# A change to a kernel

A Trainium2 kernel in Tile. Each change is traced through the code before it is run; then its result is given, and at the end why.

## The inputs

The reference program's inputs, by name, type and shape:

~~~text
x: float32 [384, 1024]
src: int32 [12672]
dst: int32 [12672]
edge_type_5: int32 [12672]
edge_type_6: int32 [12672]
L0_gnn_edge_type_weights: float32 [4]
L0_gnn_wq: float32 [1024, 1024]
L0_gnn_bq: float32 [1024]
L0_gnn_wk: float32 [1024, 1024]
L0_gnn_bk: float32 [1024]
L0_gnn_wv: float32 [1024, 1024]
L0_gnn_bv: float32 [1024]
L0_gnn_wiq: float32 [1024, 1024]
L0_gnn_biq: float32 [1024]
L0_gnn_wik: float32 [1024, 1024]
L0_gnn_bik: float32 [1024]
L0_gnn_wiv: float32 [1024, 1024]
L0_gnn_biv: float32 [1024]
L0_gnn_wo: float32 [1024, 1024]
L0_gnn_bo: float32 [1024]
L1_gnn_w_in: float32 [1024, 768]
L1_gnn_b_in: float32 [768]
L1_gnn_basis: float32 [2, 4, 768, 768]
L1_gnn_comp: float32 [2, 6, 4]
L1_gnn_root: float32 [2, 768, 768]
L1_gnn_conv_bias: float32 [2, 768]
L1_gnn_bn_gamma: float32 [2, 768]
L1_gnn_bn_beta: float32 [2, 768]
L1_gnn_w_out: float32 [768, 1024]
L1_gnn_b_out: float32 [1024]
L1_gnn_ln_gamma: float32 [1024]
L1_gnn_ln_beta: float32 [1024]
~~~

## The kernel

This version passes the check below. Parts that the changes do not touch are left out, as marked.

~~~python
import math
from contextlib import ExitStack
import numpy as np
import concourse.bass as bass
import concourse.tile as tile
from concourse import mybir
from concourse._compat import with_exitstack
F32 = mybir.dt.float32
F16 = mybir.dt.float16
BF16 = mybir.dt.bfloat16
I32 = mybir.dt.int32
AF = mybir.ActivationFunctionType
ALU = mybir.AluOpType
P = 128
N = 384
NT = N // P
E = 12672
EC = E // P
D = 1024
KD = D // P
H = 16
HD = D // H
DC = 768
KC = DC // P
HC = DC // 2
HN = N // 2
R = 6
B = 4
L = 2
LN_EPS = 1e-5
BN_EPS = 1e-5
NEG = -1e30
MT = 4
PER = 27
PAD = MT * PER
PIECES = (0, 3, 6, 9, 12, 15, 18, 21, 24, PER)
MCELLS, ACELLS = N * N, N * R * N
BQ, BK, BV, BIQ, BIK, BIV, B_IN, CB, GAM, BET, NCOL = 0, 8, 16, 24, 32, 40, 48, 54, 66, 78, 90
R_BO, R_BOUT, R_LNG, R_LNB = range(4)
@with_exitstack
def gnn_kernel(ctx: ExitStack, tc: tile.TileContext, out, x, edges, chunks, cols, rows, small,
               wq, wk, wv, wiq, wik, wiv, wo, w_in, basis, root, w_out):
    nc = tc.nc
    PSUM = bass.MemoryType.PSUM
    ctx.enter_context(tc.manual_schedule(engines={mybir.EngineType.PE, mybir.EngineType.Pool, mybir.EngineType.SP,
                                                  mybir.EngineType.DVE}))
    const = ctx.enter_context(tc.tile_pool(name="const", bufs=1))
    wpool = ctx.enter_context(tc.tile_pool(name="wpool", bufs=5))
    keep = ctx.enter_context(tc.tile_pool(name="keep", bufs=1))
    tiny = ctx.enter_context(tc.tile_pool(name="tiny", bufs=4))
    tables = ctx.enter_context(tc.tile_pool(name="tables", bufs=1, space=bass.MemoryType.DRAM))
    psum = ctx.enter_context(tc.tile_pool(name="psum", bufs=1, space=PSUM))
    ring = list(range(8))
    def bank(i, name):
        return psum.tile([P, 512], F32, tag=f"bank{i}", name=name)
    def next_bank(name, among=range(8)):
        i = next(i for i in ring if i in among)
        ring.remove(i)
        ring.append(i)
        return bank(i, name)
    def wload(src, name):
        w = wpool.tile([P, *src.shape[1:]], F32, tag="w", name=name)
        nc.sync.dma_start(w, src)
        return w
    turn = [0]
    def evacuate(dst, src, bias=None, relu=False):
        turn[0] ^= 1
        if turn[0]:
            if relu:
                nc.scalar.activation(dst, src, AF.Relu, bias=0.0 if bias is None else bias)
            elif bias is not None:
                nc.scalar.activation(dst, src, AF.Identity, bias=bias)
            else:
                nc.scalar.copy(dst, src)
        elif relu:
            if bias is None:
                nc.vector.tensor_scalar(dst, src, 0.0, None, ALU.max)
            else:
                nc.vector.tensor_scalar(dst, src, bias, 0.0, ALU.add, ALU.max)
        elif bias is not None:
            nc.vector.tensor_scalar(dst, src, bias, None, ALU.add)
        else:
            nc.vector.tensor_copy(dst, src)
    x_sb = keep.tile([P, NT, D], F32, name="x_sb")
    for t in range(NT):
        nc.sync.dma_start(x_sb[:, t, :], x[t * P:(t + 1) * P, :])
    cols_sb = const.tile([P, NCOL], F32, name="cols_sb")
    nc.scalar.dma_start(cols_sb, cols)
    small_sb = const.tile([P, 52], F32, name="small_sb")
    jp = const.tile([P, P], I32, name="jp")
    nc.gpsimd.iota(jp, pattern=[[1, P]], base=0, channel_multiplier=-1)
    ident = const.tile([P, P], F32, name="ident")
    nc.vector.tensor_scalar(ident, jp, 0.0, None, ALU.is_equal)
    ones = const.tile([P, P], F32, name="ones")
    nc.gpsimd.memset(ones, 1.0)
    hT = keep.tile([P, KD, N], F32, tag="hT", name="hT")
    mask8 = keep.tile([P, NT, N], F32, tag="mask8", name="mask8")
    def row_sums(src, n=2):
        st = tiny.tile([P, 4, 6], F32, tag="st", name="st")[:, :n, :]
        for j in range(n):
            nc.vector.bn_stats(st[:, j, :], src(j))
        return st
    def row_spread(st):
        mv = tiny.tile([P, 2], F32, tag="mv", name="mv")
        nc.vector.bn_aggr(mv, st.rearrange("p a b -> p (a b)"))
        sd = tiny.tile([P, 1], F32, tag="sd", name="sd")
        nc.vector.tensor_scalar(sd, mv[:, 1:2], LN_EPS, None, ALU.add)
        nc.scalar.activation(sd, sd, AF.Sqrt)
        return mv, sd
    def spread_of_x(t):
        return row_spread(row_sums(lambda j: x_sb[:, t, j * 512:(j + 1) * 512]))
    def norm(t, h, mv, sd, parts=1):
        nc.vector.reciprocal(sd, sd)
        for cs in np.split(np.arange(D), parts):
            cs = slice(cs[0], cs[-1] + 1)
            nc.vector.tensor_scalar(h[:, cs], x_sb[:, t, cs], mv[:, 0:1], sd, ALU.subtract, ALU.mult)
    def relu_T(dst, t, h, turns=(None, None)):
        for k in range(0, KD, 4):
            ps = next_bank("ps_h")
            for j in range(4):
                nc.tensor.transpose(ps[:, j * P:(j + 1) * P], h[:, (k + j) * P:(k + j + 1) * P], ident)
            if turns[k // 4] is not None:
                turn[0] = turns[k // 4]
            evacuate(dst[:, k:k + 4, t * P:(t + 1) * P], ps.rearrange("p (k n) -> p k n", k=4), relu=True)
    mtab = [tables.tile([MCELLS + P, 1], F32, name=f"mtab{i}") for i in range(MT)]
    atab = [tables.tile([ACELLS + P, 1], F32, name=f"atab{i}") for i in range(2)]
    keys_d = tables.tile([PAD, P], I32, name="keys_d")
    def edge_steps(ep):
        nat = ep.tile([EC, 3, P], I32, name="nat")
        nc.sync.dma_start(nat, chunks)
        edges_i = ep.tile([P, 4, EC], I32, name="edges_i")
        nc.sync.dma_start(edges_i, edges)
        none = ep.tile([P, NT * N], F32, tag="V1", name="none")
        nc.gpsimd.memset(none, 8.0 * NEG)
        zero = ep.tile([P, NT * N], F32, tag="V2", name="zero")
        nc.gpsimd.memset(zero, 0.0)
        yield
        cell_n = ep.tile([EC, P], F32, name="cell_n")
        nc.vector.scalar_tensor_tensor(cell_n, nat[:, 0, :], float(N), nat[:, 1, :], ALU.mult, ALU.add)
        keys_n = ep.tile([EC, P], I32, name="keys_n")
        nc.vector.scalar_tensor_tensor(keys_n, cell_n, 8.0, nat[:, 2, :], ALU.mult, ALU.add)
        nc.gpsimd.dma_start(keys_d[:EC], keys_n)
        own = ep.tile([P, 2, PAD], F32, name="own")
        sr = ep.tile([P, EC], F32, name="sr")
        key = ep.tile([P, EC], F32, name="key")
        nc.vector.scalar_tensor_tensor(own[:, 0, :EC], edges_i[:, 0, :], float(N), edges_i[:, 1, :], ALU.mult, ALU.add)
        nc.vector.scalar_tensor_tensor(key, own[:, 0, :EC], 8.0, edges_i[:, 3, :], ALU.mult, ALU.add)
        nc.vector.scalar_tensor_tensor(sr, edges_i[:, 0, :], float(R), edges_i[:, 3, :], ALU.mult, ALU.add)
        nc.vector.scalar_tensor_tensor(own[:, 1, :EC], sr, float(N), edges_i[:, 1, :], ALU.mult, ALU.add)
        part = ep.tile([P, 1], F32, name="part")
        nc.vector.tensor_scalar(part, jp[:, 0:1], -1.0, None, ALU.mult)
        away = ep.tile([P, 2, PAD], F32, name="away")
        for i, n in ((0, MCELLS), (1, ACELLS)):
            nc.vector.tensor_scalar(away[:, i, :EC], own[:, i, :EC], part, -1.0, ALU.subtract, ALU.mult)
            nc.vector.tensor_scalar(away[:, i, :EC], away[:, i, :EC], float(n), None, ALU.add)
        later = ep.tile([P, P], F32, name="later")
        nc.vector.tensor_scalar(later, jp, 0.0, None, ALU.is_gt)
        weigh = ep.tile([P, P], F32, name="weigh")
        nc.vector.tensor_scalar(weigh, later, 1023.0, 1.0, ALU.mult, ALU.add)
        nc.sync.dma_start(small_sb, small.to_broadcast([P, 52]))
        for i in range(MT):
            nc.sync.dma_start(mtab[i][:MCELLS, :].rearrange("(p f) o -> p (f o)", p=P), none)
        sp = ep.tile([P, 3, 4], F32, name="sp")
        nc.vector.scalar_tensor_tensor(sp[:, 0, :], small_sb[:, 0:4], -1.0, small_sb[:, 0:4], ALU.mult, ALU.min)
        nc.scalar.activation(sp[:, 0, :], sp[:, 0, :], AF.Exp)
        nc.vector.tensor_scalar(sp[:, 0, :], sp[:, 0, :], 1.0, None, ALU.add)
        nc.scalar.activation(sp[:, 0, :], sp[:, 0, :], AF.Ln)
        nc.vector.scalar_tensor_tensor(sp[:, 1, :], small_sb[:, 0:4], 0.0, sp[:, 0, :], ALU.max, ALU.add)
        nc.vector.tensor_scalar(sp[:, 2, :], sp[:, 1, :], 8.0, None, ALU.mult)
        code = ep.tile([P, EC], I32, name="code")
        nc.vector.tensor_scalar(code, edges_i[:, 2, :], 3.0, None, ALU.add)
        nc.vector.tensor_scalar(code, code, 3, None, ALU.bitwise_and)
        pick = ep.tile([P, EC], F32, name="pick")
        m_val = const.tile([P, EC], F32, name="m_val")
        nc.vector.tensor_scalar(m_val, code, 0.0, sp[:, 2, 0:1], ALU.is_equal, ALU.mult)
        for k in range(1, 4):
            nc.vector.tensor_scalar(pick, code, float(k), sp[:, 2, k:k + 1], ALU.is_equal, ALU.mult)
            nc.vector.tensor_tensor(m_val, m_val, pick, ALU.add)
        count = const.tile([P, 2, PAD], F32, name="count")
        at = const.tile([P, 2, PAD], I32, name="at")
        def tables_in(r):
            return MT if r < EC - (MT - 1) * PER else MT - 1
        def find_cells(p):
            r0, r1 = PIECES[p:p + 2]
            nt = tables_in(r0)
            keys, cells = [ep.tile([P, MT * 3, P], I32, tag=tag, name=tag, bufs=bufs)[:, :nt * (r1 - r0)]
                           for tag, bufs in (("keys", 3), ("cells", 1))]
            nc.sync.dma_start(keys.rearrange("p (j c) n -> p j (c n)", j=nt),
                              keys_d.rearrange("(j c) n -> j (c n)", j=MT)[None, :nt, r0 * P:r1 * P]
                              .to_broadcast([P, nt, (r1 - r0) * P]))
            nc.vector.tensor_scalar(cells, keys, 3, None, ALU.logical_shift_right)
            def rounds(v):
                return v.rearrange("p (j c) -> p j c", j=MT)[:, :nt, r0:r1]
            def find(i, row, mine, times, least):
                for n in range(nt * (r1 - r0)):
                    c = n // (r1 - r0) * PER + r0 + n % (r1 - r0)
                    same = ep.tile([P, P], F32, tag="same", name="same", bufs=2)
                    nc.vector.scalar_tensor_tensor(same, row[:, n, :], mine[:, c:c + 1], times,
                                                   ALU.is_equal, ALU.mult, accum_out=count[:, i, c:c + 1])
                off = ep.tile([P, MT, 3], F32, tag="off", name="off", bufs=2)[:, :nt, :]
                nc.vector.scalar_tensor_tensor(off, rounds(count[:, i, :]), least, rounds(away[:, i, :]),
                                               ALU.is_ge, ALU.mult)
                nc.vector.tensor_tensor(rounds(at[:, i, :]), off, rounds(own[:, i, :]), ALU.add)
            find(0, cells, own[:, 0, :], later, 1.0)
            return lambda: find(1, keys, key, weigh, 1024.0)
        def put_mask(c):
            nc.gpsimd.indirect_dma_start(mtab[c // PER][:, :], bass.IndirectOffsetOnAxis(at[:, 0, c:c + 1], 0),
                                         m_val[:, c:c + 1], None)
        def put_count():
            i, c = next(counts)
            nc.gpsimd.indirect_dma_start(atab[0 if i < 9 else i % 2][:, :],
                                         bass.IndirectOffsetOnAxis(at[:, 1, c:c + 1], 0),
                                         count[:, 1, c:c + 1], None, compute_op=ALU.add)
        def clear(i, r):
            nc.sync.dma_start(atab[i][:ACELLS, :].rearrange("(r p f) o -> r p (f o)", p=P, r=R)[r], zero)
        counts = enumerate(j * PER + r for r in range(PER) for j in range(tables_in(r)))
        def put_rounds(p):
            for r in range(*PIECES[p:p + 2]):
                for j in range(tables_in(r)):
                    put_mask(j * PER + r)
                for _ in range(r // 14):
                    put_count()
        rest = [find_cells(p) for p in range(3)]
        put_rounds(0)
        put_rounds(1)
        for find_more in rest:
            find_more()
        for step in range(2, 18):
            yield
            for i in {5: (0,), 6: (1,), 7: (2, 3), 8: (4, 5)}.get(step, (step - 4,) if 10 <= step < 16 else ()):
                clear(i // R, i % R)
            if step in (6, 8, 10, 12, 14, 16):
                find_cells(step // 2)()
            for p in {3: (2,), 9: (3,), 10: (4,), 11: (5,), 16: (6, 7), 17: (8,)}.get(step, ()):
                put_rounds(p)
        yield
        for i in range(EC - 13):
            put_count()
            if i == 1:
                V = [mask8] + [ep.tile([P, NT, N], F32, tag=f"V{j}", name=f"V{j}") for j in range(1, MT)]
                for v, tab in zip(V, mtab):
                    nc.gpsimd.dma_start(v, tab[:MCELLS, :].rearrange("(t p d) o -> p t (d o)", p=P, t=NT))
                for v in V[1:]:
                    given = ep.tile([P, NT, N], F32, tag="given", name="given")
                    nc.vector.tensor_scalar(given, v, 4.0 * NEG, None, ALU.is_gt)
                    nc.vector.copy_predicated(mask8, given.bitcast(I32), v)
                for n in range(NT):
                    blk = mask8[:, n, n * P:(n + 1) * P]
                    bare = ep.tile([P, P], F32, tag="bare", name="bare", bufs=2)
                    nc.vector.scalar_tensor_tensor(bare, blk, 4.0 * NEG, ident, ALU.is_lt, ALU.mult)
                    nc.vector.copy_predicated(blk, bare.bitcast(I32), sp[:, 2, 3:4].to_broadcast([P, P]))
    A = None
    def mix(l, r, At, bs=range(B)):
        for b in bs:
            w = small_sb[:, 4 + (l * R + r) * B + b:][:, :1]
            if r == 0:
                nc.scalar.activation(At[:, b], A[:, r], AF.Identity, scale=w)
            else:
                nc.vector.scalar_tensor_tensor(At[:, b], A[:, r], w, At[:, b], ALU.mult, ALU.add)
    sums = {}
    def add_up(r):
        sums[r] = late.tile([P, N], F32, tag="sum", name="sum", bufs=2)
        nc.gpsimd.tensor_tensor(sums[r], A[:, r, 0, :], A[:, r, 1, :], ALU.add)
        nc.gpsimd.tensor_tensor(sums[r], sums[r], A[:, r, 2, :], ALU.add)
    def add_tables(tab, *rs):
        for r in rs:
            nc.gpsimd.dma_start(A[:, r], tab[r], accum_op=ALU.add)
    def share(r):
        ps = next_bank("ps_cnt", ring[1:])
        nc.tensor.matmul(ps[:, :N], ones, sums[r], start=True, stop=True)
        rn = late.tile([P, N], F32, tag="rn", name="rn", bufs=2)
        nc.vector.tensor_scalar(rn, ps[:, :N], 1.0, None, ALU.max)
        nc.vector.reciprocal(rn, rn)
        nc.gpsimd.tensor_tensor(A[:, r], A[:, r], rn[:, None, :].to_broadcast([P, NT, N]), ALU.mult)
        if r + 2 < R:
            add_up(r + 2)
    with ExitStack() as inner:
        ap = inner.enter_context(tc.tile_pool(name="attn", bufs=2))
        def act_tile(name):
            return ap.tile([P, KD, N], F32, tag="T", name=name, bufs=4)
        def quarter(X, i, j):
            return X[:, i * 4:i * 4 + 4, j * HN:(j + 1) * HN]
        def node_sum(T, i, X, dst):
            a, b = {1: (quarter(X, 0, 1), quarter(X, 0, 0)), 2: (quarter(X, 1, 1), T.get(1)),
                    3: (quarter(X, 1, 1), quarter(X, 0, 1)), 4: (quarter(X, 1, 0), T.get(2))}[i]
            nc.vector.tensor_tensor(dst, a, b, ALU.subtract)
            T[i] = dst
        def output_sums(a, S):
            for i, x, y, op in ((0, a[1][0], a[1][1], ALU.add), (1, S[:, 0], a[0][0], ALU.subtract),
                                (2, a[0][0], a[1][0], ALU.subtract), (3, a[0][1], S[:, 1], ALU.subtract)):
                nc.vector.tensor_tensor(S[:, i], x, y, op)
            return S
        def multiply(ps, a, b, start=False):
            for k in range(4):
                nc.tensor.matmul(ps, a[:, k, :], b[:, k, :], start=start and k == 0, stop=(k == 3),
                                 skip_group_check=not start)
        def open_banks(name):
            pb, pc, pa = [next_bank(name)[:, :HN] for _ in range(3)]
            return pa, pb, pc
        def project(w, src, bias, name, on_part=None):
            dst = act_tile(name)
            for part in range(4):
                wt_ = wload(w[part], f"w_{name}")
                ps = [next_bank(f"ps_{name}") for _ in range(2)]
                cuts = (slice(0, HN), slice(HN, N)) if src is hT and part == 0 else (slice(0, N),)
                for c in cuts:
                    for o in range(2):
                        for k in range(KD):
                            nc.tensor.matmul(ps[o][:, c], wt_[:, k, o * P:(o + 1) * P], src[:, k, c],
                                             start=(k == 0 and c.start == 0), stop=(k == KD - 1 and c.stop == N),
                                             skip_group_check=True)
                for o in range(2):
                    oc = part * 2 + o
                    nc.scalar.activation(dst[:, oc, :], ps[o][:, :N], AF.Identity,
                                         bias=cols_sb[:, bias + oc:bias + oc + 1])
                if on_part:
                    on_part(part)
                fill(1)
            return dst
        def fill(n):
            for _ in range(n):
                if next(steps, "end") == "end":
                    break
        boB = ap.tile([P, D], F32, name="boB", bufs=1)
        with tc.tile_pool(name="edge", bufs=1, side="right") as ep:
            xn = ap.tile([P, NT, D], F32, tag="T", name="xn", bufs=4)
            with tc.manual_schedule(engines={mybir.EngineType.Activation}):
                def norm_on_act(t, mv, sd):
                    nc.vector.reciprocal(sd, sd)
                    off = tiny.tile([P, 1], F32, tag="off1", name="off1")
                    nc.vector.scalar_tensor_tensor(off, mv[:, 0:1], -1.0, sd, ALU.mult, ALU.mult)
                    nc.scalar.activation(xn[:, t, :], x_sb[:, t, :], AF.Identity, bias=off, scale=sd)
                half = lambda t: lambda j: x_sb[:, t, j * 512:(j + 1) * 512]
                ms0 = row_spread(row_sums(half(0)))
                st1 = row_sums(half(1))
                norm_on_act(0, *ms0)
                ms1 = row_spread(st1)
                st2 = row_sums(half(2))
                norm_on_act(1, *ms1)
                ms2 = row_spread(st2)
                relu_T(hT, 0, xn[:, 0, :], (0, 0))
                norm(2, xn[:, 2, :], *ms2, parts=2)
                relu_T(hT, 1, xn[:, 1, :], (1, 0))
                relu_T(hT, 2, xn[:, 2, :], (1, 0))
            steps = edge_steps(ep)
            q = project(wq, hT, BQ, "q")
            T = {}
            def sum_tile(i):
                return ep.tile([P, 4, HN], F32, tag=f"T{i}", name="T")
            plan = [(*i, part) for i in (("k", wk, BK), ("k2", wik, BIK), ("v", wv, BV)) for part in range(4)]
            loaded, S = [], []
            def prepare():
                name, w, _, part = plan[len(loaded)]
                wt_ = wload(w[part], f"w_{name}")
                loaded.append([[wt_[:, i * 4:i * 4 + 4, o * P:(o + 1) * P] for i in range(2)] for o in range(2)])
                S.append(output_sums(loaded[-1], ep.tile([P, 4, 4, P], F32, tag="S", name="S", bufs=2)))
            def at_the_end(part):
                if part == 3:
                    for i in (1, 2, 3, 4):
                        node_sum(T, i, hT, sum_tile(i))
                    prepare()
            q2 = project(wiq, q, BIQ, "q2", at_the_end)
            ctx.enter_context(tc.manual_schedule(engines={mybir.EngineType.Activation}))
            made = {}
            rest = lambda: None
            for n, (name, w, bias, part) in enumerate(plan):
                src = made["k"] if name == "k2" else hT
                if part == 0:
                    dst = made[name] = act_tile(name)
                if n + 1 < len(plan):
                    prepare()
                if n == 2:
                    nc.sync.dma_start(boB, rows[R_BO:R_BO + 1, :].to_broadcast([P, D]))
                if n < 10:
                    fill(1)
                a, s = loaded[n], S[n]
                pa, pb, pc = open_banks(f"ps_{name}")
                quads = [[dst[:, 2 * part + o, j * HN:(j + 1) * HN] for j in range(2)] for o in range(2)]
                bs = [cols_sb[:, bias + 2 * part + o:][:, :1] for o in range(2)]
                multiply(pa, a[0][0], quarter(src, 0, 0), True)
                multiply(pc, s[:, 0], T[1], True)
                nc.scalar.activation(quads[0][0], pa, AF.Identity, bias=bs[0])
                nc.scalar.activation(quads[1][1], pc, AF.Identity, bias=bs[1])
                rest()
                multiply(pa, s[:, 1], T[2])
                nc.scalar.activation(quads[0][1], pa, AF.Identity, bias=bs[0])
                multiply(pb, a[0][1], quarter(src, 1, 0), True)
                nc.vector.tensor_tensor(quads[0][0], quads[0][0], pb, ALU.add)
                ends = part == 3 and name != "v"
                follow = dst if name == "k" else hT
                if ends:
                    node_sum(T, 1, follow, sum_tile(1))
                multiply(pa, s[:, 2], T[3])
                nc.vector.tensor_tensor(quads[1][1], quads[1][1], pa, ALU.add)
                multiply(pc, s[:, 3], quarter(src, 1, 1))
                nc.vector.tensor_tensor(quads[0][1], quads[0][1], pc, ALU.add)
                if ends:
                    node_sum(T, 2, follow, sum_tile(2))
                    node_sum(T, 3, follow, sum_tile(3))
                def rest(pa=pa, a=a, t=T[4], out=quads[1][0], b=bs[1], follow=follow if ends else None):
                    multiply(pa, a[1][1], t)
                    nc.scalar.activation(out, pa, AF.Identity, bias=b)
                    if follow is not None:
                        node_sum(T, 4, follow, sum_tile(4))
                if name == "v" and part < NT:
                    nc.vector.tensor_tensor(x_sb[:, part, :], x_sb[:, part, :], boB, ALU.add)
            rest()
            k2, v = made["k2"], made["v"]
            v2 = ap.tile([P, NT, D], F32, tag="T", name="v2", bufs=4)
            def second_v(half, t, w):
                ps = next_bank("ps_v2", (4, 5, 6, 7))
                for k in range(KD):
                    nc.tensor.matmul(ps, v[:, k, t * P:(t + 1) * P], w[k // 4][:, k % 4, :],
                                     start=(k == 0), stop=(k == KD - 1))
                return lambda: nc.scalar.copy(v2[:, t, half * 512:(half + 1) * 512], ps)
            for half in range(2):
                w = [wload(wiv[half, j], "w_v2") for j in range(2)]
                for t in range(NT - 2 * half):
                    second_v(half, t, w)()
            fill(1000)
        late = ctx.enter_context(tc.tile_pool(name="late", bufs=1, side="right"))
        soft_stack = ExitStack()
        soft = soft_stack.enter_context(tc.tile_pool(name="soft", bufs=1, side="right"))
        At = late.tile([P, B, NT, N], F32, name="At")
        A = late.tile([P, R, NT, N], F32, tag="A", name="A")
        prA = keep.tile([P, KD, N], F32, tag="hT", name="prA")
        prB = soft.tile([P, KD, N], F32, name="prB")
# ... lines 428 to 430 left out
        STEPS = (H // 2) * NT
        def pair(g):
            return g // NT, g % NT
        def probs(g):
            i = g % 8
            return (prA if i < 4 else prB)[:, 2 * (i % 4):2 * (i % 4) + 2, :]
        score = {}
        def scores(g):
            hc, t = pair(g)
            score[g] = [bank(g % 2 * 2 + j, "ps_s") for j in range(2)]
            for j in range(2):
                ho = slice(j * HD, (j + 1) * HD)
                nc.tensor.matmul(score[g][j][:, :N], q2[ho, hc, t * P:(t + 1) * P], k2[ho, hc, :],
                                 start=True, stop=True)
        total = {}
        def exponents(g):
            t = g % NT
            total[g] = tiny.tile([P, 2], F32, tag="total", name="total")
            tops = tiny.tile([P, 2], F32, tag="top", name="top")
            s = []
            for j, ps in enumerate(score.pop(g)):
                s.append(soft.tile([P, N], F32, tag="s", name="s", bufs=4))
                nc.vector.tensor_tensor_reduce(s[j], ps[:, :N], mask8[:, t, :], -scale, 3.0e38,
                                               ALU.add, ALU.min, tops[:, j:j + 1])
            for j in range(2):
                nc.scalar.activation(probs(g)[:, j, :], s[j], AF.Exp, bias=tops[:, j:j + 1], scale=-1.0,
                                     accum_out=total[g][:, j:j + 1])
        def normalise(g):
            inv = tiny.tile([P, 2], F32, tag="inv", name="inv")
            nc.vector.reciprocal(inv, total.pop(g))
            for j in range(2):
                nc.vector.tensor_scalar(probs(g)[:, j, :], probs(g)[:, j, :], inv[:, j:j + 1], None, ALU.mult)
        def turned(g):
            return At[:, g % 4, 0:2, :]
        def turn_probs(g):
            p, m = pair(g)
            for j in range(2):
                ps = next_bank("ps_pT", (4, 5, 6))
                for t in range(NT):
                    nc.tensor.transpose(ps[:, t * P:(t + 1) * P], probs(NT * p + t)[:, j, m * P:(m + 1) * P], ident)
                (nc.scalar.copy if j else nc.vector.tensor_copy)(turned(g)[:, j, :], ps[:, :N])
        pso = {}
        def gather(g):
            p, m = pair(g)
            if m == 0:
                pso[p] = bank(7, "ps_o")
            for j in range(2):
                h = 2 * p + j
                nc.tensor.matmul(pso[p][j * HD:(j + 1) * HD, :N], v2[:, m, h * HD:(h + 1) * HD], turned(g)[:, j, :],
                                 start=(m == 0), stop=(m == NT - 1))
            if m == NT - 1:
                nc.scalar.activation(attT[:, p, :], pso.pop(p)[:, :N], AF.Identity, bias=cols_sb[:, BIV + p:BIV + p + 1])
        def multiply_o(ps, t, half, ks):
            for k in ks:
                nc.tensor.matmul(ps, attT[:, k, t * P:(t + 1) * P], w_o[half][k // 4][:, k % 4, :],
                                 start=(k == 0), stop=(k == KD - 1))
        LEAD = 5
# ... lines 488 to 500 left out
        for g in range(STEPS + 1):
# ... lines 502 to 510 left out
            if g == STEPS:
                ps_y = [next_bank("ps_y", range(7)) for _ in range(2)]
                multiply_o(ps_y[0], 0, 0, range(KD - 1))
            if g > 0:
                gather(g - 1)
            if f + 2 == STEPS:
                w_x = [act_tile("w_x") for _ in range(2)]
                for half in range(2):
                    nc.sync.dma_start(w_x[half], w_in[half])
                tabs = [tab[:ACELLS, :].rearrange("(t p r d) o -> r p t (d o)", p=P, r=R, t=NT) for tab in atab]
                w_first = [wload(basis[0, 0, part], "w_c") for part in range(3)]
                w_first += [wload(basis[0, 1, part], "w_c") for part in range(2)]
                for r in range(R):
                    nc.sync.dma_start(A[:, r], tabs[0][r])
                add_tables(tabs[1], 0, 1, 2)
                add_up(0)
                add_up(1)
                add_tables(tabs[1], 3, 4, 5)
        soft_stack.close()
        xtp = ctx.enter_context(tc.tile_pool(name="xtp", bufs=2, side="right"))
        spare = xtp.tile([P, 3, 4, HN], F32, tag="XT", name="spare")
        XT = xtp.tile([P, KC, N], F32, tag="XT", name="XT")
        T4 = keep.tile([P, 4, HN], F32, tag="mask8", name="T4")
        T = {}
        S = At.rearrange("p b t n -> p (b t n)")
        S = [S[:, i * 2048:(i + 1) * 2048].rearrange("p (i k o) -> p i k o", i=4, k=4) for i in range(2)]
        a = [[[w_x[oc // 3][:, i * 4:i * 4 + 4, oc % 3 * P:(oc % 3 + 1) * P] for i in range(2)]
              for oc in (2 * p, 2 * p + 1)] for p in range(3)]
        h2T = keep.tile([P, KD, N], F32, tag="hT", name="h2T")
        xn = ap.tile([P, NT, D], F32, tag="T", name="xn", bufs=4)
        for t in range(NT):
            last = t == NT - 1
            for half in range(2):
                hs = slice(half * 512, (half + 1) * 512)
                if last and half:
                    for j in range(2):
                        ps = next_bank("ps_y")[:, :256]
                        cs = slice(j * 256, (j + 1) * 256)
                        for k in range(KD):
                            nc.tensor.matmul(ps, attT[:, k, t * P:(t + 1) * P], w_o[1][k // 4][:, k % 4, cs],
                                             start=(k == 0), stop=(k == KD - 1))
                        add_y(512 + j * 256, ps)
                    continue
                if t:
                    ps = next_bank("ps_y")
                    multiply_o(ps, t, half, range(KD))
                else:
                    ps = ps_y[half]
                    if half == 0:
                        multiply_o(ps_y[1], 0, 1, range(KD - 1))
                    multiply_o(ps, 0, half, [KD - 1])
                if half == 0:
                    st = tiny.tile([P, 4, 6], F32, tag="st", name="st")
                def add_y(c0, ps):
                    cs = slice(c0, c0 + ps.shape[1])
                    nc.vector.tensor_tensor(x_sb[:, t, cs], ps, x_sb[:, t, cs], ALU.add)
                    for c in range(c0, cs.stop, 256):
                        nc.vector.bn_stats(st[:, c // 256, :], x_sb[:, t, c:c + 256])
                add_y(half * 512, ps)
            norm(t, xn[:, t, :], *row_spread(st), parts=2 if last else 1)
            if not last:
                output_sums(a[t], S[t])
            if t:
                relu_T(h2T, t - 1, xn[:, t - 1, :])
        banks = [open_banks("ps_x") for _ in range(2)]
        def first_products(p):
            pa, pb, _ = banks[p]
            multiply(pa, a[p][0][0], quarter(h2T, 0, 0), True)
            multiply(pb, a[p][0][1], quarter(h2T, 1, 0), True)
        first_products(0)
        relu_T(h2T, NT - 1, xn[:, NT - 1, :], (0, 1))
        first_products(1)
        for i in (1, 2, 3):
            node_sum(T, i, h2T, spare[:, i - 1])
        node_sum(T, 4, h2T, T4)
        rest = lambda: None
        for p in range(3):
            s = S[p % 2]
# ... lines 589 to 594 left out
            def add_up_quad(quad, ps):
                nc.vector.tensor_tensor(quad, quad, ps, ALU.add)
                nc.scalar.activation(quad, quad, AF.Relu)
            nc.scalar.activation(quads[0][0], pa, AF.Identity, bias=bs[0])
            add_up_quad(quads[0][0], pb)
            multiply(pc, s[:, 0], T[1], True)
            nc.scalar.activation(quads[1][1], pc, AF.Identity, bias=bs[1])
            rest()
            multiply(pa, s[:, 1], T[2])
            nc.scalar.activation(quads[0][1], pa, AF.Identity, bias=bs[0])
# ... lines 605 to 608 left out
            if p == 0:
                output_sums(a[2], S[0])
            def rest(pa=pa, x=a[p][1][1], quad=quads[1][0], b=bs[1]):
                multiply(pa, x, T[4])
                nc.scalar.activation(quad, pa, AF.Relu, bias=b)
        rest()
    with tc.tile_pool(name="conv", bufs=1) as cp:
        def block(X, n, i):
            return X.rearrange("p (c i) n -> p i c n", i=2)[:, i, :, n * P:(n + 1) * P]
        def node_sums(X):
            S = cp.tile([P, 4, 3, P], F32, tag="S", name="S")
            for i, a, b, op in ((0, block(X, 1, 0), block(X, 1, 1), ALU.add), (1, S[:, 0], block(X, 0, 0), ALU.subtract),
                                (2, block(X, 0, 0), block(X, 1, 0), ALU.subtract),
                                (3, block(X, 0, 1), S[:, 1], ALU.subtract)):
                nc.vector.tensor_tensor(S[:, i], a, b, op)
            return S
        def weight_sums(w):
            T13 = keep.tile([P, 3, 2, HC], F32, tag="hT", name="T13")
            T2 = keep.tile([P, 3, HC], F32, tag="mask8", name="T2")
            for c in range(3):
                nc.vector.tensor_tensor(T13[:, c], w[c][:, :, HC:], w[c][:, 0, :].rearrange("p (o d) -> p o d", o=2),
                                        ALU.subtract)
                nc.vector.tensor_tensor(T2[:, c], w[c][:, 1, HC:], T13[:, c, 0], ALU.subtract)
            return T13[:, :, 0], T2, T13[:, :, 1]
        def last_sums(w, T2):
            T4 = cp.tile([P, 3, HC], F32, tag="T4", name="T4")
            for c in range(3):
                nc.vector.tensor_tensor(T4[:, c], w[c][:, 1, :HC], T2[:, c], ALU.subtract)
            return T4
        w_first = [w_first[:3], w_first[3:]]
        def load_basis(l, b):
            w = w_first.pop(0) if w_first else []
            return w + [wload(basis[l, b, part], "w_c") for part in range(len(w), 3)]
        def shares(*rs):
            return lambda: [share(r) for r in rs]
        def mixes(l, r, *bs):
            return lambda: mix(l, r, At, bs)
# ... lines 646 to 655 left out
        def go_between(*site):
            between.pop(site, lambda: None)()
        S = node_sums(XT)
        w = load_basis(0, 0)
        T = weight_sums(w)
        for l in range(L):
            H_ = []
            rest = lambda: None
            for b in range(B):
                H_.append(cp.tile([P, NT, DC], F32, tag="H", name="H", bufs=4))
# ... lines 666 to 668 left out
                def times(ps, x, y, start=False):
                    for c in range(3):
                        nc.tensor.matmul(ps, x[:, c], y(c), start=start and c == 0, stop=(c == 2),
                                         skip_group_check=not start)
# ... lines 673 to 692 left out
                nc.vector.tensor_tensor(hs[1][1], hs[1][1], pa, ALU.add)
                def rest(pa=pa, X=XT, T4=T4, dst=hs[1][0]):
                    times(pa, block(X, 1, 1), lambda c: T4[:, c])
                    nc.scalar.copy(dst, pa)
                if b + 1 < B:
                    w = load_basis(l, b + 1)
                    T = weight_sums(w)
                go_between(l, b, 4)
            w = [wload(root[l, part], "w_c") for part in range(3)]
            XN = xtp.tile([P, KC, N], F32, tag="XT", name="XN")
# ... lines 703 to 711 left out
            else:
                rowsB = late.tile([P, 3, D], F32, tag="A", name="rowsB")
                for j, r in enumerate((R_BOUT, R_LNG, R_LNB)):
                    nc.scalar.dma_start(rowsB[:, j, :], rows[r:r + 1, :].to_broadcast([P, D]))
            def add_neighbours(o, bs):
                for b in bs:
                    for n in range(NT):
                        nc.tensor.matmul(pr[o], H_[b][:, n, o * P:(o + 1) * P], At[:, b, n, :],
                                         start=False, stop=(b == B - 1 and n == NT - 1))
            for o in range(KC):
                add_neighbours(o, (0, 1))
            for o in range(KC):
# ... lines 724 to 726 left out
                u = cp.tile([P, N], F32, tag="u", name="u", bufs=2)
                nc.scalar.activation(u, ps, AF.Relu, bias=cols_sb[:, CB + c:CB + c + 1])
                nc.vector.tensor_tensor(XN[:, o, :], u, XT[:, o, :], ALU.add)
                st = tiny.tile([P, 6], F32, tag="stb", name="stb")
                nc.vector.bn_stats(st, XN[:, o, :])
                mv = tiny.tile([P, 2], F32, tag="mvb", name="mvb")
                nc.vector.bn_aggr(mv, st)
                sc = tiny.tile([P, 3], F32, tag="sc", name="sc")
# ... lines 735 to 741 left out
                if o == 2 and l + 1 < L:
                    T = weight_sums(w)
            XT = XN
            if l + 1 < L:
                S = node_sums(XT)
# ... lines 747 to 749 left out
        for t in range(NT):
            hf = cp.tile([P, NT * DC], F32, tag="H", name="hf", bufs=4)[:, :D]
# ... lines 752 to 760 left out
            st = tiny.tile([P, 4, 6], F32, tag="st", name="st")
# ... lines 762 to 773 left out
def _by_outputs(w, n):
    *lead, i, o = w.shape
    w = w.reshape(*lead, i // P, P, n, o // n)
    m = len(lead)
    return w.transpose(*range(m), m + 2, m + 1, m, m + 3)
def _by_rows(w, n):
    *lead, i, o = w.shape
    w = w.reshape(*lead, n, i // P // n, P, o)
    m = len(lead)
    return w.transpose(*range(m), m, m + 2, m + 1, m + 3)
def _by_inputs(w):
    i, o = w.shape
    return w.reshape(2, i // P // 2, P, 2, o // 2).transpose(3, 0, 2, 1, 4)
def _column(v):
    return v.reshape(-1, P).T
def kernel(**inputs):
# ... lines 790 to 793 left out
    chunks = np.stack([a[k].reshape(EC, P) for k in ("src", "dst", "edge_type_6")], axis=1)
# ... lines 795 to 798 left out
    small = np.concatenate([g0("edge_type_weights"), g1("comp").reshape(-1)])
# ... lines 800 to 813 left out
    args = [nc.dram_tensor(k, v.shape, mybir.dt.from_np(v.dtype), kind="ExternalInput").ap()
            for k, v in arrays.items()]
    out = nc.dram_tensor("out", (N, D), F32, kind="ExternalOutput").ap()
# ... lines 817 to 820 left out
~~~

## The check

Each version is built for the chip and then run in the instruction-level simulator with its race detector on. The run must end, and the outputs must be finite and agree with the reference within bounds. A version can fail by a data race, a semaphore race, a deadlock, NaN or inf, wrong values, a read of memory that it has not written, or a refusal by the build. The simulator fills memory that was never written with NaN and refuses most reads of bytes that still belong to an earlier tile. Tile gives a tile its slot at its first write; tiles of one tag take their slots in the order in which the code first writes them, while other ready work may be reordered; a deadlock over slots is found when the kernel is built.

## Change 1, to the kernel above

~~~diff
--- before.py
+++ after.py
@@ -33,7 +33,8 @@
 MT = 4
 PER = 27
 PAD = MT * PER
-PIECES = (0, 3, 6, 9, 12, 15, 18, 21, 24, PER)
+DEALT = 7
+PIECES = (0, 1, 3, 6, 9, 12, 15, 18, 21, 24, PER)
 MCELLS, ACELLS = N * N, N * R * N
 BQ, BK, BV, BIQ, BIK, BIV, B_IN, CB, GAM, BET, NCOL = 0, 8, 16, 24, 32, 40, 48, 54, 66, 78, 90
 R_BO, R_BOUT, R_LNG, R_LNB = range(4)
@@ -84,6 +85,10 @@
     x_sb = keep.tile([P, NT, D], F32, name="x_sb")
     for t in range(NT):
         nc.sync.dma_start(x_sb[:, t, :], x[t * P:(t + 1) * P, :])
+    nat = const.tile([EC, 3, P], I32, name="nat")
+    nc.sync.dma_start(nat, chunks)
+    cell_n = const.tile([EC, P], F32, name="cell_n")
+    keys_n = const.tile([EC, P], I32, name="keys_n")
     cols_sb = const.tile([P, NCOL], F32, name="cols_sb")
     nc.scalar.dma_start(cols_sb, cols)
     small_sb = const.tile([P, 52], F32, name="small_sb")
@@ -94,6 +99,9 @@
     ones = const.tile([P, P], F32, name="ones")
     nc.gpsimd.memset(ones, 1.0)
     hT = keep.tile([P, KD, N], F32, tag="hT", name="hT")
+    ps = next_bank("ps_warm")
+    for _ in range(22):
+        nc.tensor.matmul(ps[:, :P], ones, ones, start=True, stop=True)
     mask8 = keep.tile([P, NT, N], F32, tag="mask8", name="mask8")
     def row_sums(src, n=2):
         st = tiny.tile([P, 4, 6], F32, tag="st", name="st")[:, :n, :]
@@ -125,21 +133,15 @@
     mtab = [tables.tile([MCELLS + P, 1], F32, name=f"mtab{i}") for i in range(MT)]
     atab = [tables.tile([ACELLS + P, 1], F32, name=f"atab{i}") for i in range(2)]
     keys_d = tables.tile([PAD, P], I32, name="keys_d")
-    def edge_steps(ep):
-        nat = ep.tile([EC, 3, P], I32, name="nat")
-        nc.sync.dma_start(nat, chunks)
+    def edge_steps(ep, none, zero):
         edges_i = ep.tile([P, 4, EC], I32, name="edges_i")
         nc.sync.dma_start(edges_i, edges)
-        none = ep.tile([P, NT * N], F32, tag="V1", name="none")
-        nc.gpsimd.memset(none, 8.0 * NEG)
-        zero = ep.tile([P, NT * N], F32, tag="V2", name="zero")
-        nc.gpsimd.memset(zero, 0.0)
+        nc.sync.dma_start(small_sb, small.to_broadcast([P, 52]))
+        def clear_mask(i):
+            nc.sync.dma_start(mtab[i][:MCELLS, :].rearrange("(p f) o -> p (f o)", p=P), none)
+        clear_mask(0)
+        clear_mask(1)
         yield
-        cell_n = ep.tile([EC, P], F32, name="cell_n")
-        nc.vector.scalar_tensor_tensor(cell_n, nat[:, 0, :], float(N), nat[:, 1, :], ALU.mult, ALU.add)
-        keys_n = ep.tile([EC, P], I32, name="keys_n")
-        nc.vector.scalar_tensor_tensor(keys_n, cell_n, 8.0, nat[:, 2, :], ALU.mult, ALU.add)
-        nc.gpsimd.dma_start(keys_d[:EC], keys_n)
         own = ep.tile([P, 2, PAD], F32, name="own")
         sr = ep.tile([P, EC], F32, name="sr")
         key = ep.tile([P, EC], F32, name="key")
@@ -157,9 +159,6 @@
         nc.vector.tensor_scalar(later, jp, 0.0, None, ALU.is_gt)
         weigh = ep.tile([P, P], F32, name="weigh")
         nc.vector.tensor_scalar(weigh, later, 1023.0, 1.0, ALU.mult, ALU.add)
-        nc.sync.dma_start(small_sb, small.to_broadcast([P, 52]))
-        for i in range(MT):
-            nc.sync.dma_start(mtab[i][:MCELLS, :].rearrange("(p f) o -> p (f o)", p=P), none)
         sp = ep.tile([P, 3, 4], F32, name="sp")
         nc.vector.scalar_tensor_tensor(sp[:, 0, :], small_sb[:, 0:4], -1.0, small_sb[:, 0:4], ALU.mult, ALU.min)
         nc.scalar.activation(sp[:, 0, :], sp[:, 0, :], AF.Exp)
@@ -197,7 +196,7 @@
                     same = ep.tile([P, P], F32, tag="same", name="same", bufs=2)
                     nc.vector.scalar_tensor_tensor(same, row[:, n, :], mine[:, c:c + 1], times,
                                                    ALU.is_equal, ALU.mult, accum_out=count[:, i, c:c + 1])
-                off = ep.tile([P, MT, 3], F32, tag="off", name="off", bufs=2)[:, :nt, :]
+                off = ep.tile([P, MT, 3], F32, tag="off", name="off", bufs=2)[:, :nt, :r1 - r0]
                 nc.vector.scalar_tensor_tensor(off, rounds(count[:, i, :]), least, rounds(away[:, i, :]),
                                                ALU.is_ge, ALU.mult)
                 nc.vector.tensor_tensor(rounds(at[:, i, :]), off, rounds(own[:, i, :]), ALU.add)
@@ -208,7 +207,7 @@
                                          m_val[:, c:c + 1], None)
         def put_count():
             i, c = next(counts)
-            nc.gpsimd.indirect_dma_start(atab[0 if i < 9 else i % 2][:, :],
+            nc.gpsimd.indirect_dma_start(atab[0 if i < 18 - DEALT else i % 2][:, :],
                                          bass.IndirectOffsetOnAxis(at[:, 1, c:c + 1], 0),
                                          count[:, 1, c:c + 1], None, compute_op=ALU.add)
         def clear(i, r):
@@ -218,23 +217,26 @@
             for r in range(*PIECES[p:p + 2]):
                 for j in range(tables_in(r)):
                     put_mask(j * PER + r)
-                for _ in range(r // 14):
+                if r >= DEALT:
                     put_count()
-        rest = [find_cells(p) for p in range(3)]
-        put_rounds(0)
-        put_rounds(1)
+        rest = [find_cells(0)]
+        clear_mask(2)
+        clear_mask(3)
+        rest += [find_cells(p) for p in (1, 2)]
+        for p in range(3):
+            put_rounds(p)
         for find_more in rest:
             find_more()
         for step in range(2, 18):
             yield
             for i in {5: (0,), 6: (1,), 7: (2, 3), 8: (4, 5)}.get(step, (step - 4,) if 10 <= step < 16 else ()):
                 clear(i // R, i % R)
-            if step in (6, 8, 10, 12, 14, 16):
-                find_cells(step // 2)()
-            for p in {3: (2,), 9: (3,), 10: (4,), 11: (5,), 16: (6, 7), 17: (8,)}.get(step, ()):
+            if step in (3, 6, 8, 10, 12, 14, 16):
+                find_cells(max(3, step // 2 + 1))()
+            for p in {8: (3,), 9: (4,), 10: (5,), 11: (6,), 16: (7, 8), 17: (9,)}.get(step, ()):
                 put_rounds(p)
         yield
-        for i in range(EC - 13):
+        for i in range(EC - PER + DEALT):
             put_count()
             if i == 1:
                 V = [mask8] + [ep.tile([P, NT, N], F32, tag=f"V{j}", name=f"V{j}") for j in range(1, MT)]
@@ -262,9 +264,6 @@
         sums[r] = late.tile([P, N], F32, tag="sum", name="sum", bufs=2)
         nc.gpsimd.tensor_tensor(sums[r], A[:, r, 0, :], A[:, r, 1, :], ALU.add)
         nc.gpsimd.tensor_tensor(sums[r], sums[r], A[:, r, 2, :], ALU.add)
-    def add_tables(tab, *rs):
-        for r in rs:
-            nc.gpsimd.dma_start(A[:, r], tab[r], accum_op=ALU.add)
     def share(r):
         ps = next_bank("ps_cnt", ring[1:])
         nc.tensor.matmul(ps[:, :N], ones, sums[r], start=True, stop=True)
@@ -297,7 +296,7 @@
         def open_banks(name):
             pb, pc, pa = [next_bank(name)[:, :HN] for _ in range(3)]
             return pa, pb, pc
-        def project(w, src, bias, name, on_part=None):
+        def project(w, src, bias, name, on_part=None, on_start=None):
             dst = act_tile(name)
             for part in range(4):
                 wt_ = wload(w[part], f"w_{name}")
@@ -309,6 +308,8 @@
                             nc.tensor.matmul(ps[o][:, c], wt_[:, k, o * P:(o + 1) * P], src[:, k, c],
                                              start=(k == 0 and c.start == 0), stop=(k == KD - 1 and c.stop == N),
                                              skip_group_check=True)
+                        if on_start:
+                            on_start = on_start()
                 for o in range(2):
                     oc = part * 2 + o
                     nc.scalar.activation(dst[:, oc, :], ps[o][:, :N], AF.Identity,
@@ -323,6 +324,10 @@
                     break
         boB = ap.tile([P, D], F32, name="boB", bufs=1)
         with tc.tile_pool(name="edge", bufs=1, side="right") as ep:
+            none = ep.tile([P, NT * N], F32, tag="V1", name="none")
+            nc.gpsimd.memset(none, 8.0 * NEG)
+            zero = ep.tile([P, NT * N], F32, tag="V2", name="zero")
+            nc.gpsimd.memset(zero, 0.0)
             xn = ap.tile([P, NT, D], F32, tag="T", name="xn", bufs=4)
             with tc.manual_schedule(engines={mybir.EngineType.Activation}):
                 def norm_on_act(t, mv, sd):
@@ -331,19 +336,22 @@
                     nc.vector.scalar_tensor_tensor(off, mv[:, 0:1], -1.0, sd, ALU.mult, ALU.mult)
                     nc.scalar.activation(xn[:, t, :], x_sb[:, t, :], AF.Identity, bias=off, scale=sd)
                 half = lambda t: lambda j: x_sb[:, t, j * 512:(j + 1) * 512]
-                ms0 = row_spread(row_sums(half(0)))
-                st1 = row_sums(half(1))
-                norm_on_act(0, *ms0)
-                ms1 = row_spread(st1)
+                norm_on_act(0, *row_spread(row_sums(half(0))))
+                ms1 = row_spread(row_sums(half(1)))
+                nc.vector.scalar_tensor_tensor(cell_n, nat[:, 0, :], float(N), nat[:, 1, :], ALU.mult, ALU.add)
+                norm_on_act(1, *ms1)
                 st2 = row_sums(half(2))
-                norm_on_act(1, *ms1)
+                nc.vector.scalar_tensor_tensor(keys_n, cell_n, 8.0, nat[:, 2, :], ALU.mult, ALU.add)
+                nc.gpsimd.dma_start(keys_d[:EC], keys_n)
                 ms2 = row_spread(st2)
                 relu_T(hT, 0, xn[:, 0, :], (0, 0))
                 norm(2, xn[:, 2, :], *ms2, parts=2)
                 relu_T(hT, 1, xn[:, 1, :], (1, 0))
-                relu_T(hT, 2, xn[:, 2, :], (1, 0))
-            steps = edge_steps(ep)
-            q = project(wq, hT, BQ, "q")
+            steps = edge_steps(ep, none, zero)
+            def last_chunk():
+                with tc.manual_schedule(engines={mybir.EngineType.Activation}):
+                    relu_T(hT, 2, xn[:, 2, :], (1, 0))
+            q = project(wq, hT, BQ, "q", on_start=last_chunk)
             T = {}
             def sum_tile(i):
                 return ep.tile([P, 4, HN], F32, tag=f"T{i}", name="T")
@@ -520,12 +528,14 @@
                 tabs = [tab[:ACELLS, :].rearrange("(t p r d) o -> r p t (d o)", p=P, r=R, t=NT) for tab in atab]
                 w_first = [wload(basis[0, 0, part], "w_c") for part in range(3)]
                 w_first += [wload(basis[0, 1, part], "w_c") for part in range(2)]
+                for r in range(2):
+                    nc.sync.dma_start(A[:, r], tabs[0][r])
                 for r in range(R):
-                    nc.sync.dma_start(A[:, r], tabs[0][r])
-                add_tables(tabs[1], 0, 1, 2)
-                add_up(0)
-                add_up(1)
-                add_tables(tabs[1], 3, 4, 5)
+                    nc.gpsimd.dma_start(A[:, r], tabs[1][r], accum_op=ALU.add)
+                    if r + 2 < R:
+                        nc.gpsimd.dma_start(A[:, r + 2], tabs[0][r + 2])
+                    if 0 < r < 3:
+                        add_up(r - 1)
         soft_stack.close()
         xtp = ctx.enter_context(tc.tile_pool(name="xtp", bufs=2, side="right"))
         spare = xtp.tile([P, 3, 4, HN], F32, tag="XT", name="spare")
~~~

### Trace

1. Hunks in order.
- `DEALT = 7`; `PIECES` gains a cut at 1: ten pieces, the first two of 1 and 2 rounds.
- `nat`, `cell_n`, `keys_n` move to `const`.
- 22 warm-up matmuls into `ps_warm` (bank 0).
- `edge_steps` takes `none`, `zero`; `small_sb` load and `clear_mask(0)`, `(1)` precede the first `yield`.
- `off` is cut to `:r1 - r0`.
- `put_count` uses `atab[0]` for `i < 11`.
- `put_rounds` issues one count per round from `r >= 7`; new step tables; tail of `EC - PER + DEALT` trips.
- `add_tables` removed.
- `project` gains `on_start`.
- `none`, `zero` memsets move up; `cell_n`, `keys_n`, `keys_d` are written inside the norm block; `relu_T(hT, 2, ...)` becomes `last_chunk`.
- Loads of `A` are split between the sync and gpsimd queues.

2. Count totals. EC = 99; `tables_in(r)` is 4 for r < 99 - 81 = 18, else 3, so `counts` yields 72 + 27 = 99 items. Rounds 7..26 take 20; the tail takes 99 - 27 + 7 = 79. Sum 99: `next(counts)` never runs dry. The old code had 13 + 86.

3. Piece schedule. Pieces: p0 (0,1), p1 (1,3), p2 (3,6), p3 (6,9), p4 (9,12), p5 (12,15), p6 (15,18), p7 (18,21), p8 (21,24), p9 (24,27). `find_cells(max(3, step // 2 + 1))` gives steps 3, 6, 8, 10, 12, 14, 16 → p3, 4, 5, 6, 7, 8, 9. `put_rounds`: p3 at 8, p4 at 9, p5 at 10, p6 at 11, p7 and p8 at 16, p9 at 17. Every piece is found once, no later than its put. No piece straddles 18, so `nt` holds across a piece.

4. Does a count scatter meet an uncleared table? Clears: `atab[0]` r0 at step 5, r1 at 6, r2-3 at 7, r4-5 at 8; `atab[1]` r0..r5 at steps 10..15 (`step - 4` = 6..11). The first counts come from p3 at step 8, rounds 7 and 8 (i = 0, 1), and within that step the `clear` loop stands above `put_rounds`. p4: i = 2..4; p5: 5..7; p6: 8..10; all below `18 - DEALT` = 11, so `atab[0]`. At step 16 p7 starts with i = 11, `11 % 2` = 1, after the last clear of `atab[1]` at step 15. Each scatter names `atab[..][:, :]` whole, overlapping every clear, so the dependency is traced in the right direction.

5. Are `at[:, 1, c]` and `count[:, 1, c]` written for those columns? Item i belongs to round i // 4 for i below 72; i = 0..19 are rounds 0..4, in p0..p2, whose `find_more()` calls run before the step loop. The tail starts after p9 is found at step 16. All written.

6. Mask tables. `clear_mask(0)`, `(1)` precede the first `yield`; `(2)`, `(3)` follow `find_cells(0)` and precede `put_rounds(0)`, which scatters to all four. Round order inside each table is unchanged. `none` (tag V1) is last read by `clear_mask(3)`, `zero` (V2) by the step-15 clear; tiles `V1`, `V2` are first written in the tail.

7. Short pieces. p0: `keys[:, :4]`, source columns 0:128 of four tables; `rounds` is [P, 4, 1], which the cut `off` now matches; p1 gives [P, 4, 2]. For p1, n = 0..7 gives c = 1, 2, 28, 29, 55, 56, 82, 83. Largest `keys_d` row read: table 3, round 17, row 98, inside `keys_d[:EC]`. Slots: `keys` has `bufs` 3 and three are held until `find_more`; p3's load follows them. `cells` (one slot) is read only by `find(0, ...)` inside its own call.

8. Generator progress: segment 1 at q part 0, segment 2 at part 1, then step s on call s + 2. Calls: 4 + 4 + 10 = 18 reach step 16; `fill(1000)` finishes 17 and the tail. The number of yields is unaltered.

9. Moved writes. `nat` is loaded into `const` before `cell_n` reads it; `keys_n` follows `cell_n`; `keys_d[:EC]` is stored before any `find_cells`. The store is I32 to I32. `const` grows by 1536 + 512 + 512 bytes and `ep` shrinks by as much; the total is not formed here. Tag `st` has four slots and each tile is consumed by `row_spread`.

10. Warm-up. `ones` is set by the gpsimd memset above it. Each matmul is its own group (`start=True, stop=True`) on 128 columns of bank 0, never read. The ring becomes 1..7, 0.

11. Banks around `last_chunk`. `relu_T` for t = 0 takes banks 1, 2; t = 1 takes 3, 4; q part 0 takes 5, 6; `last_chunk` takes 7 and 0. The open groups sit in 5 and 6, so its transposes clear no bits of theirs. Bank 0's previous tile has only the earlier warm matmuls as users. The shifted ring later is governed by the tags, each bank still returning after seven others.

12. Order of `last_chunk` against reads of `hT`. `HN` = 192; the first cut reads `src[:, k, 0:192]`, node tiles 0 and 1, both written by the `relu_T` calls before `project`. `on_start()` fires after o = 0 of that cut and returns `None`, so once. The second cut, 192:384, needs columns 256:384, written by `last_chunk` above it. `xn[:, 2, :]` comes from `norm(2, ...)`. On DVE, `norm(2)` precedes the evacuation; on PE the transposes need only `xn`, `ident` and banks 7, 0. No cycle forms. In the second cut `start` is false and the bits were cleared for the whole bank by the first; the Trainium skill's page "PSUM — Partial Sum Buffer" states that a matmul without the first flag overwrites where the bit is clear.

13. Loads of `A`. Sync writes `A[:, 0]`, `A[:, 1]`. Trip r = 0: accumulate into A0, plain load A2. r = 1: accumulate A1, load A3, `add_up(0)`. r = 2: accumulate A2, load A4, `add_up(1)`. r = 3: accumulate A3, load A5. r = 4, 5: accumulate only. Every plain load precedes its accumulate in code, and each `add_up` follows its accumulate. The Trainium skill's page "DMA: Bandwidth & Descriptors" states that two DMAs on one queue are not ordered and that an accumulating DMA needs the earlier one's semaphore. The pair A2 load, A2 accumulate is now same-queue; both name `A[:, 2]` of a pool tile, outside any critical section, so Tile traces the dependency and supplies the wait. `sum` has two slots, both taken as before. Except for `shares`, the callers of `share` are in left-out lines.

14. Weighing. No certain fault appears: counts add to 99, clears precede scatters, reads follow writes. The riskiest new access is the accumulate `nc.gpsimd.dma_start(A[:, r], tabs[1][r], accum_op=ALU.add)` behind a same-queue load, closed by `nc.gpsimd.dma_start(A[:, r + 2], tabs[0][r + 2])` being traced two trips earlier on the same slice. SBUF space is the remaining unknown. The version should pass.

Verdict before the run: it passes the check (chance of passing: 82 in 100).

### Result

The version passed the check. It also gave the right result on a Trainium2 chip.

## Why change 1 passed

A near version deadlocked:

~~~text
DeadlockException: Deadlock detected!
Tile keys_391 (needed by I-393, InstDMACopy from kernel.py::189) is waiting for a slot of tag 'keys' (without tag= or offset=, a tile's tag is its name) of pool 'edge' (bufs=3); all of that tag's slots are held by keys_322, keys_337, keys_360.
If the tiles on a line above must be live at the same time, raise bufs= for their tag or give some of them another tag.
  line 822, in kernel: with tile.TileContext(nc) as tc:
~~~

From that version to this one (the hunks that bear on the fault; 5 others are left out):

~~~diff
--- before.py
+++ after.py
@@ -222,5 +220,8 @@
                 if r >= DEALT:
                     put_count()
-        rest = [find_cells(p) for p in range(4)]
+        rest = [find_cells(0)]
+        clear_mask(2)
+        clear_mask(3)
+        rest += [find_cells(p) for p in (1, 2)]
         for p in range(3):
             put_rounds(p)
@@ -231,7 +232,7 @@
             for i in {5: (0,), 6: (1,), 7: (2, 3), 8: (4, 5)}.get(step, (step - 4,) if 10 <= step < 16 else ()):
                 clear(i // R, i % R)
-            if step in (6, 8, 10, 12, 14, 16):
-                find_cells(step // 2 + 1)()
-            for p in {3: (3,), 9: (4,), 10: (5,), 11: (6,), 16: (7, 8), 17: (9,)}.get(step, ()):
+            if step in (3, 6, 8, 10, 12, 14, 16):
+                find_cells(max(3, step // 2 + 1))()
+            for p in {8: (3,), 9: (4,), 10: (5,), 11: (6,), 16: (7, 8), 17: (9,)}.get(step, ()):
                 put_rounds(p)
         yield
~~~

The tightest place is tag `keys`: `("keys", 3)` gives three slots. `find_cells` returns `lambda: find(1, keys, key, weigh, 1024.0)`, so each `keys` tile stays live until its `find_more()` runs. The rule comes from the code and the message: no more tiles of a tag may be live at once than its `bufs`.

The near version had `rest = [find_cells(p) for p in range(4)]`, four tiles before any `find_more()`. The fourth load, `I-393` into `keys_391`, waits for a slot held by `keys_322`, `keys_337` and `keys_360`, the three `keys` tiles written before it, those of pieces 0 to 2. Their last readers are DVE instructions written after piece 3's `logical_shift_right`, which needs that load. Those readers each write a tile of tag `same`, and tiles of one tag are first written in code order. They therefore come after the `same` tiles of piece 3's `find(0, ...)`, which read the `cells` made from that load. This closes the cycle. The build found it, so no program reached a chip.

This version holds three: `rest = [find_cells(0)]`, then `rest += [find_cells(p) for p in (1, 2)]`. Piece 3 moves to step 3 through `find_cells(max(3, step // 2 + 1))()`, after all three `find_more()` calls, and that call runs its second half at once. Its put moves to step 8, below the last clear of `atab[0]`. The kernel before the change was safe through `range(3)`.

The trace in hindsight. The forecast was right. Step 7 decided it: three `keys` tiles held against `bufs` 3, piece 3's load after them.

Step 8 is false: "step s on call s + 2", "18 reach step 16". Step s runs on call s + 1; 18 calls finish step 17, and `fill(1000)` runs only the tail.

Step 11 is false twice. "open groups sit in 5 and 6": only bank 5's group has started when `last_chunk` runs. "returning after seven others": `ps_v2` draws from four banks, `ps_pT` from three.

Step 9 left the SBUF total unformed; step 13 rested on left-out lines and assumed Tile's wait between same-queue DMAs. The result settles SBUF space, and the race detector found nothing unordered on `A`.

To carry over. When a change splits a deferred stage into more pieces, as with `find_cells` returning a closure over `keys`, count the tiles of that tag written before the first deferred reader runs and compare the count with the tag's `bufs`.
